# A change to a kernel

A Trainium2 kernel in Tile for eight cores. Each change is traced through the code before it is run; then its result is given, and at the end why.

## The inputs

From the reference program:

~~~python
kernel_name = 'mk_seq_preln_d1_jaxref_r4_71c0b6'
~~~

The reference program's inputs, by name, type and shape, before any split over the cores:

~~~text
L0_attn_X: bfloat16 [8, 512, 256]
L0_attn_Wq: bfloat16 [256, 1024]
L0_attn_Wk: bfloat16 [256, 256]
L0_attn_Wv: bfloat16 [256, 256]
L0_attn_Wo: bfloat16 [1024, 256]
L0_ffn_ln1_g: bfloat16 [256]
L0_ffn_ln1_b: bfloat16 [256]
L0_ffn_w1: bfloat16 [1024, 256]
L0_ffn_b1: bfloat16 [1024]
L0_ffn_ln2_g: bfloat16 [1024]
L0_ffn_ln2_b: bfloat16 [1024]
L0_ffn_w2: bfloat16 [256, 1024]
L0_ffn_b2: bfloat16 [256]
~~~

## The kernel

This version passes the check below.

~~~python
from contextlib import ExitStack
import ml_dtypes
import numpy as np
import concourse.bass as bass
from concourse import mybir
from concourse.libnrt import PhysicalAddress, get_dma_mask_from_physical, logical_to_physical_core_id
BF = mybir.dt.bfloat16
F32 = mybir.dt.float32
ALU = mybir.AluOpType
ACT = mybir.ActivationFunctionType
AX = mybir.AxisListType
ET = mybir.EngineType
NT = 7
QW = 55
KW = 122
EPS = 1e-5
BIG = 1e30
def input_shard_spec():
    return {"L0_attn_X": (("core_a", "core_b", "hbm"), None, None)}
def bcast(ap, dims):
    return bass.AP(tensor=ap.tensor, offset=ap.offset, ap=[ap.ap[0]] + dims)
def kernel(tc, ins, outs):
    nc = tc.nc
    x = ins["L0_attn_X"]
    out = outs[0]
    q = np.arange(64)[:, None]
    k = np.arange(128)[None, :]
    ok0 = k <= q
    ok1 = (k <= q + 64) & ((k < 4) | (k >= q + 1))
    j = k - 4
    ok2 = (j < 0) | ((q <= j) & (j <= q + 63))
    ml = np.stack([np.where(o, 0.0, -BIG) for o in (ok0, ok1, ok2)], 1)
    ml = np.concatenate([ml, ml], 0).astype(ml_dtypes.bfloat16)
    qq = np.arange(512)[:, None]
    kk_ = np.arange(512)[None, :]
    mf = np.where((kk_ <= qq) & ((kk_ < 4) | (kk_ >= qq - 63)), 0.0, -3e38).astype(ml_dtypes.bfloat16)
    ident_d = nc.inline_tensor(np.eye(128).astype(ml_dtypes.bfloat16), name="ident_c")
    ml_d = nc.inline_tensor(ml.reshape(128, 384), name="maskl_c")
    mf_d = nc.inline_tensor(mf, name="maskf_c")
    with (
        tc.sbuf_pool(name="const", bufs=1) as cp,
        tc.sbuf_pool(name="work", bufs=2) as wp,
        tc.psum_pool(name="psum", bufs=1) as pp,
        ExitStack() as es,
    ):
        xt = cp.tile([128, 4, 256], BF, name="xt")
        xv = x[0].rearrange("(i p) d -> p i d", p=128)
        nc.sync.dma_start(out=xt[:, 0:2, :], in_=xv[:, 0:2, :])
        nc.scalar.dma_start(out=xt[:, 2:4, :], in_=xv[:, 2:4, :])
        ident = cp.tile([128, 128], BF, name="ident")
        nc.scalar.dma_start(out=ident[:], in_=ident_d[:, :])
        wk = cp.tile([128, 2, 256], BF, name="wk")
        wv = cp.tile([128, 2, 256], BF, name="wv")
        wq = cp.tile([128, 2, 1024], BF, name="wq")
        nc.scalar.dma_start(out=wk[:], in_=ins["L0_attn_Wk"].rearrange("(k p) n -> p k n", p=128))
        wqv = ins["L0_attn_Wq"].rearrange("(k p) (cc half c d) -> k cc half p c d", p=128, cc=2, half=2, c=4)
        wqd = wq[:].rearrange("p k (cc c half d) -> k cc half p c d", cc=2, half=2, c=4)
        for cc in range(2):
            for half in range(2):
                for kk in range(2):
                    nc.sync.dma_start(out=wqd[kk, cc, half], in_=wqv[kk, cc, half])
        nc.scalar.dma_start(out=wv[:], in_=ins["L0_attn_Wv"].rearrange("(k p) n -> p k n", p=128))
        maskl = cp.tile([128, 3, 128], BF, name="maskl")
        nc.sync.dma_start(out=maskl[:].rearrange("p a b -> p (a b)"), in_=ml_d[:, :])
        pid = nc.gpsimd.partition_id()
        own = cp.tile([128, 512], BF, name="own")
        og = cp.tile([128, 2], BF, name="og")
        nc.gpsimd.dma_start(out=own[:, 0:256], in_=ins["L0_ffn_w1"][bass.ds(pid * 128, 128), :])
        vecs = cp.tile([32, 128], BF, name="vecs")
        nc.vector.memset(vecs[:], 0.0)
        for name, r0, n in (
            ("ln1_g", 0, 2),
            ("ln1_b", 2, 2),
            ("b1", 4, 8),
            ("ln2_g", 12, 8),
            ("ln2_b", 20, 8),
        ):
            nc.sync.dma_start(
                out=vecs[r0 : r0 + n, :],
                in_=ins["L0_ffn_" + name].rearrange("(n p) -> n p", p=128),
            )
        b2row = cp.tile([1, 256], BF, name="b2row")
        nc.sync.dma_start(out=b2row[:], in_=ins["L0_ffn_b2"].rearrange("(o n) -> o n", o=1))
        wo = cp.tile([128, 8, 256], BF, name="wo")
        wov = ins["L0_attn_Wo"].rearrange("(cc half c d) n -> cc half d c n", cc=2, half=2, c=4, d=64)
        for cc in range(2):
            for half in range(2):
                nc.sync.dma_start(
                    out=wo[half * 64 : half * 64 + 64, cc * 4 : cc * 4 + 4, :], in_=wov[cc, half]
                )
        maskf = cp.tile([128, 4, 512], BF, name="maskf")
        nc.sync.dma_start(out=maskf[:], in_=mf_d.rearrange("(i p) n -> p i n", p=128))
        ones = cp.tile([128, 128], BF, name="ones")
        nc.vector.memset(ones[:], 1.0)
        ones32 = cp.tile([128, 128], F32, name="ones32")
        nc.vector.memset(ones32[:], 1.0)
        mhalf = cp.tile([128, 2], F32, name="mhalf")
        nc.vector.memset(mhalf[:], -0.5)
        xT = cp.tile([128, 2, 520], BF, name="xT")
        qT = cp.tile([128, 8, 520], BF, name="qT")
        kp = cp.tile([128, 2, 520], BF, name="kp")
        vn = cp.tile([128, 4, 4, 65], BF, name="vn")
        v = cp.tile([128, 8, 4, 65], BF, name="v")
        rall = cp.tile([128, 9, 2, 4], F32, name="rall")
        w2g = cp.tile([128, 8, 256], BF, name="w2g")
        for t in (xT[:, :, 512:520], qT[:, :, 512:520], kp[:, :, 512:520]):
            nc.vector.memset(t, 0.0)
        for t in (vn[:, :, :, 64:65], rall[:]):
            nc.vector.memset(t, 1.0)
        def warm(n):
            wt = pp.tile([128, 512], F32, name="warm", tag="s", bufs=2)
            for i in range(n):
                nc.tensor.matmul(
                    wt[:], lhsT=ones[:], rhs=bcast(ones[:, 0:1], [[0, 4], [1, 128]]), start=True, stop=True
                )
        wall = cp.tile([128, 8, 772], BF, name="wall")
        mineW = cp.tile([128, 772], BF, name="mineW")
        aall = cp.tile([128, 8, 2], F32, name="aall")
        every = [cp.tile([128, 8, 256], BF, name="every%d" % i) for i in range(4)]
        mine = [cp.tile([128, 256], BF, name="mine%d" % i) for i in range(4)]
        cl = es.enter_context(
            tc.collective(
                replica_groups=[list(range(8))],
                shared_outs=[aall[:], wall[:]] + [e[:] for e in every],
                sems=6,
            )
        )
        st4 = cp.tile([128, 4, 6], F32, name="st4")
        mv4 = cp.tile([128, 4, 2], F32, name="mv4")
        rs4 = cp.tile([128, 4], F32, name="rs4")
        xn = cp.tile([128, 4, 256], BF, name="xn")
        def norm1_stats():
            for h in range(2):
                for i in (2 * h, 2 * h + 1):
                    nc.vector.bn_stats(out=st4[:, i, :], in_=xt[:, i, :])
                for i in (2 * h, 2 * h + 1):
                    nc.vector.bn_aggr(out=mv4[:, i, :], in_=st4[:, i, :])
                rs = rs4[:, 2 * h : 2 * h + 2]
                nc.vector.tensor_scalar(
                    out=rs, in0=mv4[:, 2 * h : 2 * h + 2, 1], scalar1=EPS, scalar2=None, op0=ALU.add
                )
                nc.gpsimd.tensor_tensor(out=rs, in0=rs, in1=mhalf[:], op=ALU.pow)
                if h == 1:
                    nc.gpsimd.dma_start(
                        out=own[:, 256:512].rearrange("p (c h) -> p c h", c=2),
                        in_=ins["L0_ffn_w2"].rearrange("(c p) h -> p c h", p=128)[:, :, bass.ds(pid * 128, 128)],
                    )
        def norm1(h):
            pT = pp.tile([128, 2, 256], BF, name="pT", tag="s", bufs=2)
            for e in range(2):
                i = 2 * h + e
                nc.vector.tensor_scalar(
                    out=xn[:, i, :],
                    in0=xt[:, i, :],
                    scalar1=mv4[:, i, 0:1],
                    scalar2=rs4[:, i : i + 1],
                    op0=ALU.subtract,
                    op1=ALU.mult,
                )
                for c in range(2):
                    nc.tensor.transpose(
                        pT[:, c, e * 128 : e * 128 + 128], xn[:, i, c * 128 : c * 128 + 128], ident[:]
                    )
            dst = xT[:, :, h * 256 : h * 256 + 256]
            if h == 0:
                nc.scalar.copy(out=dst, in_=pT[:])
            else:
                nc.vector.tensor_copy(out=dst, in_=pT[:])
        def queries(h, c):
            pq = pp.tile([128, 2, 256], F32, name="pq", tag="o" if h == 0 and c < 4 else "y", bufs=2)
            for e in range(2):
                for kk in range(2):
                    nc.tensor.matmul(
                        pq[:, e, :],
                        lhsT=wq[:, kk, (c + e) * 128 : (c + e) * 128 + 128],
                        rhs=xT[:, kk, h * 256 : h * 256 + 256],
                        start=kk == 0,
                        stop=kk == 1,
                    )
            dst = qT[:, c : c + 2, h * 256 : h * 256 + 256]
            if h == 1 or c % 4 == 0:
                nc.scalar.copy(out=dst, in_=pq[:])
            else:
                nc.vector.tensor_copy(out=dst, in_=pq[:])
        kA = cp.tile([128, 2, NT, KW], BF, name="kA")
        def keys():
            for cc in range(2):
                pk = pp.tile([128, 512], F32, name="pk", tag="s", bufs=2)
                for kk in range(2):
                    nc.tensor.matmul(
                        pk[:],
                        lhsT=wk[:, kk, cc * 128 : cc * 128 + 128],
                        rhs=xT[:, kk, 0:512],
                        start=kk == 0,
                        stop=kk == 1,
                    )
                if cc == 0:
                    nc.scalar.copy(out=kp[:, cc, 0:512], in_=pk[:])
                else:
                    nc.vector.tensor_copy(out=kp[:, cc, 0:512], in_=pk[:])
            for cc in range(2):
                nc.vector.tensor_copy(out=kA[:, cc, :, 0:4], in_=bcast(kp[:, cc, 0:4], [[0, NT], [1, 4]]))
                nc.vector.tensor_copy(
                    out=kA[:, cc, :, 4:KW], in_=bcast(kp[:, cc, 65:66], [[QW, NT], [1, 118]])
                )
        def vals(t2):
            pv = pp.tile([128, 2, 4, 64], F32, name="pv", tag="o", bufs=2)
            for e in range(2):
                t = t2 * 2 + e
                for kk in range(2):
                    nc.tensor.matmul(
                        pv[:, e, :, :],
                        lhsT=xT[:, kk, t * 128 : t * 128 + 128],
                        rhs=wv[:, kk, :],
                        start=kk == 0,
                        stop=kk == 1,
                    )
            dst = vn[:, t2 * 2 : t2 * 2 + 2, :, 0:64]
            if t2 == 0:
                nc.scalar.copy(out=dst, in_=pv[:])
            else:
                nc.vector.tensor_copy(out=dst, in_=pv[:])
        def windows():
            nc.sync.dma_start(
                out=v[0:4, 1:8].rearrange("p t a b -> p t (a b)"), in_=bcast(vn[0:4, 0], [[0, 7], [1, 260]])
            )
            for t in range(1, 8):
                a = 65 + QW * (t - 1)
                b = min(a + 118, 512)
                m = (a // 128 + 1) * 128
                for lo, hi in ((a, m), (m, b)):
                    if lo < hi:
                        r = 4 + lo - a
                        nc.sync.dma_start(
                            out=v[r : r + hi - lo, t].rearrange("p a b -> p (a b)"),
                            in_=vn[lo % 128 : lo % 128 + hi - lo, lo // 128].rearrange("p a b -> p (a b)"),
                        )
        yT = cp.tile([128, 8, 520], BF, name="yT")
        units = [(0, 0, 64, 0, 64), (0, 1, 128, 64, 64)] + [
            (t, 2, KW - t // 7, 73 + QW * t, QW) for t in range(1, 8)
        ]
        def scores(ui):
            t, mi, nk, q0, nq = units[ui]
            ps = pp.tile([128, 2, 512], F32, name="ps_s", tag="s", bufs=2)
            for half in range(2):
                hs = slice(half * 64, half * 64 + nq)
                nc.tensor.matmul(
                    ps[0:nk, half, 0 : 8 * nq],
                    lhsT=maskl[hs, mi, 0:nk],
                    rhs=bcast(ident[hs, half * 64 : half * 64 + 1], [[0, 8], [1, nq]]),
                    start=True,
                    stop=False,
                )
            for cc in range(2):
                for half in range(2):
                    hs = slice(half * 64, half * 64 + 64)
                    nc.tensor.matmul(
                        ps[0:nk, half, cc * 4 * nq : (cc + 1) * 4 * nq],
                        lhsT=kp[hs, cc, 0:nk] if t == 0 else kA[hs, cc, t - 1, 0:nk],
                        rhs=qT[hs, cc * 4 : cc * 4 + 4, q0 : q0 + nq],
                        start=False,
                        stop=cc == 1,
                    )
            p = wp.tile([128, 2, 512], BF, name="p", bufs=3)
            nc.scalar.activation(
                out=p[0:nk, :, 0 : 8 * nq], in_=ps[0:nk, :, 0 : 8 * nq], func=ACT.Exp, scale=0.125
            )
            return p
        yns = {}
        def values(ui, pm):
            t, mi, nk, q0, nq = units[ui]
            yn = wp.tile([128, 2, 2, 2, 64], BF, name="yn", bufs=4)
            yns[ui] = yn
            pos = []
            if ui >= 7:
                both = pp.tile([128, 2, 512], F32, name="po_s", tag="s", bufs=2)
            for cc in range(2):
                if ui >= 7:
                    po = both[:, cc, 0:260].rearrange("p (a b d) -> p a b d", a=2, b=2)
                else:
                    po = pp.tile([128, 2, 2, 65], F32, name="po", tag="o", bufs=2)
                pos.append(po)
                for half in range(2):
                    for hp in range(2):
                        o = cc * 4 * nq + hp * 2 * nq
                        nc.tensor.matmul(
                            po[0 : 2 * nq, hp, half, :],
                            lhsT=pm[0:nk, half, o : o + 2 * nq],
                            rhs=(v[0:nk, t] if t else vn[0:nk, 0])[:, cc * 2 + half, :],
                            start=True,
                            stop=True,
                        )
            for cc in range(2):
                nc.vector.reciprocal(
                    out=rall[0 : 2 * nq, ui, cc, :].rearrange("p (a b) -> p a b", a=2),
                    in_=pos[cc][0 : 2 * nq, :, :, 64],
                )
            for cc in range(2):
                nc.vector.tensor_tensor(
                    out=yn[0 : 2 * nq, cc].rearrange("p a b d -> p (a b) d"),
                    in0=pos[cc][0 : 2 * nq].rearrange("p a b d -> p (a b) d")[:, :, 0:64],
                    in1=bcast(rall[0 : 2 * nq, ui, cc, :], [[1, 4], [0, 64]]),
                    op=ALU.mult,
                )
        def turn(ui):
            t, mi, nk, q0, nq = units[ui]
            yn = yns[ui]
            py = pp.tile([128, 8 * 64], BF, name="py", tag="y", bufs=2)
            for cc in range(2):
                for hp in range(2):
                    o = (cc * 4 + hp * 2) * nq
                    nc.tensor.transpose(
                        py[:, o : o + 2 * nq],
                        yn[0 : 2 * nq, cc, hp].rearrange("p b d -> p (b d)"),
                        ident[0 : 2 * nq, 0 : 2 * nq],
                    )
            dst = yT[:, :, q0 : q0 + nq]
            pv = py[:, 0 : 8 * nq].rearrange("p (c q) -> p c q", q=nq)
            if ui == 8:
                nc.vector.tensor_copy(out=dst, in_=pv)
            else:
                nc.scalar.copy(out=dst, in_=pv)
        av = cp.tile([128, 2], F32, name="av")
        vc = cp.tile([128, 32], F32, name="vc")
        vcb = cp.tile([128, 32], BF, name="vcb")
        def ternary_sums():
            asum = cp.tile([128, 2], F32, name="asum")
            junk = cp.tile([128, 512], BF, name="junk")
            for i in range(2):
                fs = slice(i * 256, i * 256 + 256)
                nc.vector.scalar_tensor_tensor(
                    out=junk[:, fs],
                    in0=own[:, fs],
                    scalar=-1.0,
                    in1=own[:, fs],
                    op0=ALU.mult,
                    op1=ALU.max,
                    accum_out=asum[:, i : i + 1],
                )
            cl.remote_dma_broadcast_einops(
                aall[:], asum[:], remote_sem=cl.sems[4], repeat="R p f -> S p R f"
            )
            cl.wait_inc(cl.sems[4], 16, acquire=[aall[:]])
        def ternary_weights():
            pa = pp.tile([128, 8, 2], F32, name="pa", tag="y", bufs=2)
            nc.tensor.matmul(
                pa[:].rearrange("p r w -> p (r w)"),
                lhsT=ones32[:],
                rhs=aall[:].rearrange("p r w -> p (r w)"),
                start=True,
                stop=True,
            )
            thr = cp.tile([128, 4], F32, name="thr")
            nc.vector.tensor_reduce(
                out=av[:], in_=pa[:].rearrange("p r w -> p w r"), axis=AX.X, op=ALU.add
            )
            nc.vector.tensor_scalar(
                out=av[:], in0=av[:], scalar1=1.0 / 262144, scalar2=1e-5, op0=ALU.mult, op1=ALU.max
            )
            nc.vector.tensor_scalar(out=thr[:, 0:2], in0=av[:], scalar1=0.5, scalar2=None, op0=ALU.mult)
            nc.vector.tensor_scalar(out=thr[:, 2:4], in0=av[:], scalar1=-0.5, scalar2=None, op0=ALU.mult)
            lo = cp.tile([128, 512], BF, name="lo")
            hi = cp.tile([128, 512], BF, name="hi")
            hls.extend([lo, hi, thr])
        def ternary_split(i):
            lo, hi, thr = hls
            fs = slice(i * 256, i * 256 + 256)
            nc.gpsimd.tensor_scalar(
                out=lo[:, fs], in0=own[:, fs], scalar1=thr[:, 2 + i : 3 + i], scalar2=None, op0=ALU.is_lt
            )
        def ternary_join(i):
            lo, hi, thr = hls
            fs = slice(i * 256, i * 256 + 256)
            nc.vector.scalar_tensor_tensor(
                out=hi[:, fs], in0=own[:, fs], scalar=thr[:, i : i + 1], in1=lo[:, fs], op0=ALU.is_gt, op1=ALU.subtract
            )
        hls = []
        def ternary_turn():
            hi = hls[1]
            pw = pp.tile([128, 512], BF, name="pw", tag="y", bufs=2)
            for c in range(4):
                nc.tensor.transpose(pw[:, c * 128 : c * 128 + 128], hi[:, c * 128 : c * 128 + 128], ident[:])
            nc.scalar.copy(out=mineW[:, 0:512], in_=pw[:])
            ogf = cp.tile([128, 2], F32, name="ogf")
            nc.vector.tensor_scalar(out=ogf[:], in0=og[:], scalar1=av[:, 1:2], scalar2=None, op0=ALU.mult)
            nc.vector.tensor_copy(out=og2[:], in_=ogf[:])
            nc.vector.tensor_scalar(
                out=mineW[:, 512:768], in0=mineW[:, 256:512], scalar1=ogf[:, 0:1], scalar2=None, op0=ALU.mult
            )
        og2 = cp.tile([128, 2], BF, name="og2")
        def ternary_send():
            pcol = pp.tile([128, 2, 2], F32, name="pcol", tag="y", bufs=2)
            for c in range(2):
                nc.tensor.matmul(
                    pcol[:, c, :],
                    lhsT=mineW[:, 256 + c * 128 : 384 + c * 128],
                    rhs=og2[:],
                    start=True,
                    stop=True,
                )
            nc.vector.tensor_copy(out=mineW[:, 768:772], in_=pcol[:].rearrange("p c k -> p (c k)"))
            cl.remote_dma_broadcast_einops(
                wall[:], mineW[:], remote_sem=cl.sems[5], repeat="R p f -> S p R f"
            )
            cl.wait_inc(cl.sems[5], 16, acquire=[wall[:]])
        bfull = cp.tile([128, 256], F32, name="bfull")
        gs = cp.tile([128, 256], F32, name="gs")
        def vectors():
            pvec = pp.tile([128, 32], BF, name="pvec", tag="y", bufs=2)
            nc.tensor.transpose(pvec[:], vecs[:], ident[0:32, 0:32])
            nc.vector.tensor_copy(out=vc[:], in_=pvec[:])
            nc.vector.tensor_copy(out=vcb[:], in_=vc[:])
        cs = cp.tile([128, 4], BF, name="cs")
        def row_sums():
            csf = cp.tile([128, 4], F32, name="csf")
            nc.vector.tensor_reduce(
                out=csf[:], in_=wall[:, :, 768:772].rearrange("p r k -> p k r"), axis=AX.X, op=ALU.add
            )
            nc.vector.tensor_copy(out=cs[:], in_=csf[:])
        def rows():
            pgb = pp.tile([128, 2, 256], F32, name="pgb", tag="y", bufs=2)
            for w in range(2):
                for c in range(2):
                    cols = slice(c * 128, c * 128 + 128)
                    nc.tensor.matmul(
                        pgb[:, w, cols],
                        lhsT=bcast(cs[:, c * 2 + w : c * 2 + w + 1], [[0, 128]]),
                        rhs=ident[:],
                        start=True,
                        stop=w == 0,
                    )
                    if w:
                        nc.tensor.matmul(
                            pgb[:, w, cols], lhsT=ones[0:1, :], rhs=b2row[:, cols], start=False, stop=True
                        )
            nc.scalar.activation(out=gs[:], in_=pgb[:, 0, :], func=ACT.Copy, scale=1.0 / 1024)
            nc.scalar.copy(out=bfull[:], in_=pgb[:, 1, :])
        def center(eng, jjs):
            for jj in jjs:
                eng.tensor_tensor(
                    out=w2g[:, jj, :], in0=wall[:, jj, 512:768], in1=gs[:], op=ALU.subtract
                )
        yT4 = yT[:, :, 0:512].rearrange("p c (i q) -> p c i q", q=128)
        x2 = cp.tile([128, 4, 256], F32, name="x2")
        zz = cp.tile([128, 4, 256], BF, name="zz")
        hT = cp.tile([128, 2, 512], BF, name="hT")
        uT = cp.tile([128, 8, 4, 129], BF, name="uT")
        nc.vector.memset(uT[:, :, :, 128:129], 1.0)
        pos = {}
        mvs = {}
        mv2 = cp.tile([128, 2], F32, name="mv2")
        rs2 = cp.tile([128, 1], F32, name="rs2")
        def project(i, cs=range(8)):
            if 0 in cs:
                pos[0] = pp.tile([128, 256], F32, name="pw_o", tag="y", bufs=2)
                nc.tensor.matmul(pos[0][:], lhsT=ident[:], rhs=xt[:, i, :], start=True, stop=False)
            for c in cs:
                nc.tensor.matmul(pos[0][:], lhsT=yT4[:, c, i, :], rhs=wo[:, c, :], start=False, stop=c == 7)
        def stats(i):
            po = pos[0]
            st = wp.tile([128, 6], F32, name="st", bufs=4)
            if i == 2:
                mv, rs = mv2, rs2
            else:
                mv = wp.tile([128, 2], F32, name="mv", bufs=4)
                rs = wp.tile([128, 1], F32, name="rs", bufs=4)
            nc.vector.bn_stats(out=st[:], in_=po[:])
            nc.vector.bn_aggr(out=mv[:], in_=st[:])
            nc.vector.tensor_scalar(
                out=rs[:], in0=mv[:, 1:2], scalar1=1.0 + EPS, scalar2=EPS * EPS, op0=ALU.mult, op1=ALU.add
            )
            nc.gpsimd.tensor_tensor(out=rs[:], in0=rs[:], in1=mhalf[:, 0:1], op=ALU.pow)
            mvs[0] = (mv, rs)
        def keep(i, eng):
            if eng is nc.scalar:
                eng.copy(out=x2[:, i, :], in_=pos[0][:])
            else:
                eng.tensor_copy(out=x2[:, i, :], in_=pos[0][:])
        def standard(i, src):
            mv, rs = (mv2, rs2) if i == 2 else mvs[0]
            nc.vector.tensor_scalar(
                out=zz[:, i, :], in0=src, scalar1=mv[:, 0:1], scalar2=rs[:], op0=ALU.subtract, op1=ALU.mult
            )
        def addb(i):
            nc.gpsimd.tensor_tensor(out=x2[:, i, :], in0=x2[:, i, :], in1=bfull[:], op=ALU.add)
        def turn_hidden(tiles):
            n = len(tiles) * 128
            ts = slice(tiles[0] * 128, tiles[0] * 128 + n)
            pz = pp.tile([128, 2, 256], BF, name="pz", tag="o" if n > 128 else "y", bufs=2)
            for c in range(2):
                for e, i in enumerate(tiles):
                    nc.tensor.transpose(
                        pz[:, c, e * 128 : e * 128 + 128], zz[:, i, c * 128 : c * 128 + 128], ident[:]
                    )
            for c in range(2):
                nc.vector.tensor_scalar(
                    out=hT[:, c, ts],
                    in0=pz[:, c, 0:n],
                    scalar1=vc[:, c : c + 1],
                    scalar2=vc[:, 2 + c : 3 + c],
                    op0=ALU.mult,
                    op1=ALU.add,
                )
        def gelu_table():
            nc.scalar.activation(out=junk1[:], in_=ones32[0:1, 0:1], func=ACT.Gelu)
        junk1 = cp.tile([1, 1], F32, name="junk1")
        def hidden(tiles, jjs=range(8)):
            n = len(tiles) * 128
            ts = slice(tiles[0] * 128, tiles[0] * 128 + n)
            for jj in jjs:
                pu = pp.tile([128, 256], F32, name="pu", tag="so"[jj % 2] if n > 128 else "oyo"[jj % 3] if tiles[0] == 3 else "o", bufs=2)
                for c in range(2):
                    nc.tensor.matmul(
                        pu[:, 0:n],
                        lhsT=wall[:, jj, c * 128 : c * 128 + 128],
                        rhs=hT[:, c, ts],
                        start=c == 0,
                        stop=c == 1,
                    )
                nc.scalar.activation(
                    out=uT[:, jj, tiles[0] : tiles[0] + len(tiles), 0:128],
                    in_=pu[:, 0:n].rearrange("p (e q) -> p e q", q=128),
                    func=ACT.Gelu,
                    scale=av[:, 0:1],
                    bias=vc[:, 4 + jj : 5 + jj],
                )
        def guard():
            ok = cp.tile([128, 72], F32, name="ok")
            cnt = cp.tile([128, 1], F32, name="cnt")
            rf = rall[:].rearrange("p a b c -> p (a b c)")
            nc.vector.tensor_scalar(out=ok[:], in0=rf, scalar1=1e-30, scalar2=None, op0=ALU.is_gt)
            nc.vector.scalar_tensor_tensor(
                out=ok[:], in0=rf, scalar=1e30, in1=ok[:], op0=ALU.is_lt, op1=ALU.mult, accum_out=cnt[:]
            )
            return cnt
        def verdict(cnt):
            bad = cp.tile([1, 1], mybir.dt.int32, name="bad")
            pc = pp.tile([1, 1], F32, name="pc", tag="s", bufs=2)
            nc.tensor.matmul(pc[:], lhsT=cnt[:], rhs=ones32[:, 0:1], start=True, stop=True)
            nc.vector.tensor_scalar(
                out=bad[:], in0=pc[:], scalar1=128 * 72 - 0.5, scalar2=None, op0=ALU.is_lt
            )
            return bad
        def redo(bad):
            flag = nc.values_load(
                bad[0:1, 0:1], engines=[ET.PE, ET.DVE, ET.Activation, ET.Pool, ET.SP], min_val=0, max_val=1
            )
            with tc.If(flag > 0):
                vp = cp.tile([128, 4, 2, 128], BF, name="vp")
                for t in range(4):
                    pv = pp.tile([128, 256], F32, name="pvf", tag="o", bufs=2)
                    for kk in range(2):
                        nc.tensor.matmul(
                            pv[:],
                            lhsT=xT[:, kk, t * 128 : t * 128 + 128],
                            rhs=wv[:, kk, :],
                            start=kk == 0,
                            stop=kk == 1,
                        )
                    nc.vector.tensor_copy(out=vp[:, t].rearrange("p a b -> p (a b)"), in_=pv[:])
                kf = cp.tile([128, 512], BF, name="kf")
                vf = cp.tile([128, 4, 128], BF, name="vf")
                with tc.For_i(0, 2) as cc:
                    nc.vector.tensor_copy(out=kf[:], in_=kp[:, bass.ds(cc, 1), 0:512])
                    nc.vector.tensor_copy(out=vf[:], in_=vp[:, :, bass.ds(cc, 1), :])
                    with tc.For_i(0, 4) as c4:
                        with tc.For_i(0, 4) as i:
                            exact(kf, vf, cc * 4 + c4, i)
                with tc.For_i(0, 2) as i:
                    ii = bass.ds(i, 1)
                    project(ii)
                    stats(ii)
                    keep(ii, nc.vector)
                    standard(ii, x2[:, ii, :])
                project(2)
                stats(2)
                keep(2, nc.vector)
                turn_hidden([0, 1])
                hidden([0, 1], range(4))
        def exact(kf, vf, c, i):
            qf = wp.tile([128, 128], BF, name="qf", bufs=2)
            qv = qT[:, :, 0:512].rearrange("p c (i q) -> p c i q", q=128)
            nc.vector.tensor_copy(out=qf[:], in_=qv[:, bass.ds(c, 1), bass.ds(i, 1), :])
            for half in range(2):
                hs = slice(half * 64, half * 64 + 64)
                ps = pp.tile([128, 512], F32, name="psf", tag="o", bufs=2)
                nc.tensor.matmul(ps[:], lhsT=qf[hs, :], rhs=kf[hs, :], start=True, stop=True)
                sm = wp.tile([128, 512], F32, name="smf", bufs=2)
                mx = wp.tile([128, 4], F32, name="mxf", bufs=2)
                pr = wp.tile([128, 512], BF, name="prf", bufs=2)
                pt = wp.tile([128, 4, 128], BF, name="ptf", bufs=2)
                nc.vector.tensor_tensor(out=sm[:], in0=ps[:], in1=maskf[:, bass.ds(i, 1), :], op=ALU.add)
                nc.vector.tensor_reduce(out=mx[:, 0:1], in_=sm[:], axis=AX.X, op=ALU.max)
                nc.vector.tensor_scalar(
                    out=mx[:, 1:2], in0=mx[:, 0:1], scalar1=-0.125, scalar2=None, op0=ALU.mult
                )
                nc.scalar.activation(
                    out=sm[:], in_=sm[:], func=ACT.Exp, scale=0.125, bias=mx[:, 1:2], accum_out=mx[:, 2:3]
                )
                nc.vector.reciprocal(out=mx[:, 3:4], in_=mx[:, 2:3])
                nc.vector.tensor_scalar(
                    out=pr[:], in0=sm[:], scalar1=mx[:, 3:4], scalar2=None, op0=ALU.mult
                )
                pq = pp.tile([128, 4, 128], BF, name="pqf", tag="y", bufs=2)
                for t in range(4):
                    nc.tensor.transpose(pq[:, t, :], pr[:, t * 128 : t * 128 + 128], ident[:])
                nc.vector.tensor_copy(out=pt[:], in_=pq[:])
                po = pp.tile([128, 128], F32, name="pof", tag="y", bufs=2)
                for t in range(4):
                    nc.tensor.matmul(po[:], lhsT=vf[:, t, :], rhs=pt[:, t, :], start=t == 0, stop=t == 3)
                yv = yT[hs, :, 0:512].rearrange("p c (i q) -> p c i q", q=128)
                nc.vector.tensor_copy(out=yv[:, bass.ds(c, 1), bass.ds(i, 1), :], in_=po[hs, :])
        def final_gram(pg, i, jjs=range(8)):
            for jj in jjs:
                nc.tensor.matmul(
                    pg, lhsT=uT[:, jj, i, 0:128], rhs=uT[:, jj, i, :], start=jj == 0, stop=jj == 7
                )
        def final_out(pf, i, jjs=range(8)):
            for jj in jjs:
                nc.tensor.matmul(
                    pf, lhsT=uT[:, jj, i, 0:128], rhs=w2g[:, jj, :], start=jj == 0, stop=jj == 7
                )
        def final_stats(pgs):
            sc = wp.tile([128, 5, 2], F32, name="sc", bufs=4)
            n = len(pgs)
            for k, pg in enumerate(pgs):
                jk = wp.tile([128, 128], F32, name="jk", bufs=2)
                nc.vector.tensor_scalar(
                    out=sc[:, 1, k : k + 1], in0=pg[:, 128:129], scalar1=1.0 / 1024, scalar2=None, op0=ALU.mult
                )
                nc.vector.scalar_tensor_tensor(
                    out=jk[:],
                    in0=pg[:, 0:128],
                    scalar=1.0 / 1024,
                    in1=ident[:],
                    op0=ALU.mult,
                    op1=ALU.mult,
                    accum_out=sc[:, 0, k : k + 1],
                )
            nc.vector.tensor_tensor(out=sc[:, 2, 0:n], in0=sc[:, 1, 0:n], in1=sc[:, 1, 0:n], op=ALU.mult)
            nc.vector.scalar_tensor_tensor(
                out=sc[:, 3, 0:n], in0=sc[:, 0, 0:n], scalar=EPS, in1=sc[:, 2, 0:n], op0=ALU.add, op1=ALU.subtract
            )
            nc.gpsimd.tensor_tensor(out=sc[:, 4, 0:n], in0=sc[:, 3, 0:n], in1=mhalf[:, 0:n], op=ALU.pow)
            return [sc[:, 4, k : k + 1] for k in range(n)]
        def final_add(pf, rstd, i):
            nc.vector.scalar_tensor_tensor(
                out=mine[i][:], in0=pf, scalar=rstd, in1=x2[:, i, :], op0=ALU.mult, op1=ALU.add
            )
        def send(i):
            ov = out[:, i * 128 : i * 128 + 128, :].rearrange("r p d -> p r d")
            for arm in tc.SwitchCoreId([ET.Pool, ET.SP]):
                lg = arm.logical
                rank = lg % 8
                if rank == 0:
                    n = 0
                    for r in range(1, 8):
                        s = logical_to_physical_core_id(lg + r, arm.node_id_4, trn_type="TRN2")
                        n += bin(get_dma_mask_from_physical(s, arm.pa.phys)).count("1")
                    nc.sync.dma_start(out=ov[:, 0, :], in_=mine[i][:])
                    cl.wait_inc(cl.sems[i], n, acquire=[every[i][:]])
                    nc.sync.dma_start(out=ov[:, 1:8, :], in_=every[i][:, 1:8, :])
                else:
                    dst = PhysicalAddress.from_phys(
                        logical_to_physical_core_id(lg - rank, arm.node_id_4, trn_type="TRN2")
                    )
                    cl.remote_dma(
                        every[i][:, rank, :],
                        mine[i][:],
                        remote_sem=cl.sems[i],
                        pid=dst.pnc,
                        routing_id=dst.rid,
                        dma_engine_mask=get_dma_mask_from_physical(arm.pa.phys, dst.phys),
                    )
        with tc.manual_schedule():
            warm(10)
            norm1_stats()
            for k, name in enumerate(("ln2_g", "ln2_b")):
                nc.gpsimd.dma_start(
                    out=og[:, k : k + 1],
                    in_=ins["L0_ffn_" + name].rearrange("(p o) -> p o", o=1)[bass.ds(pid * 128, 128), :],
                )
            norm1(0)
            norm1(1)
            queries(0, 0)
            queries(0, 2)
            queries(0, 4)
            queries(0, 6)
            ternary_sums()
            keys()
            vals(0)
            ps = {}
            for ui in range(9):
                ps[ui] = scores(ui)
                if ui == 0:
                    vals(1)
                    windows()
                if ui == 1:
                    ternary_weights()
                    ternary_split(0)
                    ternary_split(1)
                if ui < 4:
                    queries(1, ui * 2)
                if ui == 2:
                    vectors()
                    ternary_join(0)
                    ternary_join(1)
                if ui == 3:
                    ternary_turn()
                if ui == 4:
                    ternary_send()
                    project(0, range(4))
                if ui == 5:
                    project(0, range(4, 8))
                if ui == 6:
                    keep(0, nc.scalar)
                if ui == 7:
                    row_sums()
                    project(1)
                    stats(1)
                if ui >= 1:
                    values(ui - 1, ps[ui - 1])
                if ui == 8:
                    rows()
                if ui >= 2:
                    turn(ui - 2)
                if ui == 5:
                    stats(0)
                if ui == 6:
                    standard(0, x2[:, 0, :])
                if ui == 7:
                    keep(1, nc.scalar)
            standard(1, x2[:, 1, :])
            center(nc.gpsimd, [0, 1, 2, 3])
            values(8, ps[8])
            turn(7)
            gelu_table()
            turn_hidden([0, 1])
            project(2)
            keep(2, nc.scalar)
            cnt = guard()
            turn(8)
            bad = verdict(cnt)
            stats(2)
            hidden([0, 1], range(4))
        redo(bad)
        with tc.manual_schedule():
            standard(2, x2[:, 2, :])
            project(3)
            hidden([0, 1], [4, 5])
            turn_hidden([2])
            center(nc.gpsimd, [4, 5])
            center(nc.vector, [6])
            stats(3)
            center(nc.gpsimd, [7])
            hidden([0, 1], range(6, 8))
            pf01 = pp.tile([128, 2, 512], F32, name="pf01", tag="s", bufs=2)
            pg01 = pp.tile([128, 2, 512], F32, name="pg01", tag="s", bufs=2)
            gs01 = [pg01[:, e, 0:129] for e in range(2)]
            for jj in range(8):
                if jj in (3, 6):
                    hidden([2], [jj // 3 - 1])
                for e in range(2):
                    final_gram(gs01[e], e, [jj])
            standard(3, pos[0][:])
            rstd01 = final_stats(gs01)
            nc.vector.tensor_tensor(out=x2[:, 3, :], in0=pos[0][:], in1=bfull[:], op=ALU.add)
            addb(0)
            addb(1)
            fill = [(e, jj) for e in range(2) for jj in range(8)]
            for jj in range(2, 8):
                hidden([2], [jj])
                for e, k in fill[(jj - 2) * 2 : (jj - 1) * 2]:
                    final_out(pf01[:, e, 0:256], e, [k])
                if jj == 3:
                    turn_hidden([3])
            hidden([3], [0, 1, 2])
            for e, k in fill[12:]:
                final_out(pf01[:, e, 0:256], e, [k])
            for e in range(2):
                final_add(pf01[:, e, 0:256], rstd01[e], e)
            send(0)
            addb(2)
            send(1)
            pfg2 = pp.tile([128, 2, 512], F32, name="pfg2", tag="s", bufs=2)
            pf2, pg2 = pfg2[:, 0, 0:256], pfg2[:, 1, 0:129]
            pg3 = pp.tile([128, 129], F32, name="pg", tag="y", bufs=2)
            pf3 = pp.tile([128, 256], F32, name="pf", tag="s", bufs=2)
            hidden([3], [3])
            final_gram(pg2, 2, range(3))
            final_out(pf2, 2, range(3))
            hidden([3], [4])
            final_gram(pg2, 2, range(3, 6))
            final_out(pf2, 2, range(3, 6))
            hidden([3], [5, 6])
            final_gram(pg2, 2, range(6, 8))
            final_out(pf2, 2, range(6, 8))
            rstd2 = final_stats([pg2])
            hidden([3], [7])
            final_gram(pg3[:], 3, range(7))
            final_out(pf3[:], 3, range(2))
            final_gram(pg3[:], 3, [7])
            final_add(pf2, rstd2[0], 2)
            rstd3 = final_stats([pg3])
            send(2)
            final_out(pf3[:], 3, range(2, 8))
            final_add(pf3[:], rstd3[0], 3)
            send(3)
~~~

## The check

Each version is built for the chip and then run in the instruction-level simulator with its race detector on. The run must end, and the outputs must be finite and agree with the reference within bounds. A version can fail by a data race, a semaphore race, a deadlock, NaN or inf, wrong values, a read of memory that it has not written, or a refusal by the build. The simulator fills memory that was never written with NaN and refuses most reads of bytes that still belong to an earlier tile. Tile gives a tile its slot at its first write; tiles of one tag take their slots in the order in which the code first writes them, while other ready work may be reordered; a deadlock over slots is found when the kernel is built.

## Change 1, to the kernel above

~~~diff
--- before.py
+++ after.py
@@ -448,22 +448,20 @@
         nc.vector.memset(uT[:, :, :, 128:129], 1.0)
         pos = {}
         mvs = {}
-        mv2 = cp.tile([128, 2], F32, name="mv2")
-        rs2 = cp.tile([128, 1], F32, name="rs2")
-        def project(i, cs=range(8)):
+        def project(i, cs=range(8), into=None):
+            if into is not None:
+                pos[0] = into
+            elif 0 in cs:
+                pos[0] = pp.tile([128, 256], F32, name="pw_o", tag="y", bufs=2)
             if 0 in cs:
-                pos[0] = pp.tile([128, 256], F32, name="pw_o", tag="y", bufs=2)
                 nc.tensor.matmul(pos[0][:], lhsT=ident[:], rhs=xt[:, i, :], start=True, stop=False)
             for c in cs:
                 nc.tensor.matmul(pos[0][:], lhsT=yT4[:, c, i, :], rhs=wo[:, c, :], start=False, stop=c == 7)
         def stats(i):
             po = pos[0]
             st = wp.tile([128, 6], F32, name="st", bufs=4)
-            if i == 2:
-                mv, rs = mv2, rs2
-            else:
-                mv = wp.tile([128, 2], F32, name="mv", bufs=4)
-                rs = wp.tile([128, 1], F32, name="rs", bufs=4)
+            mv = wp.tile([128, 2], F32, name="mv", bufs=4)
+            rs = wp.tile([128, 1], F32, name="rs", bufs=4)
             nc.vector.bn_stats(out=st[:], in_=po[:])
             nc.vector.bn_aggr(out=mv[:], in_=st[:])
             nc.vector.tensor_scalar(
@@ -477,7 +475,7 @@
             else:
                 eng.tensor_copy(out=x2[:, i, :], in_=pos[0][:])
         def standard(i, src):
-            mv, rs = (mv2, rs2) if i == 2 else mvs[0]
+            mv, rs = mvs[0]
             nc.vector.tensor_scalar(
                 out=zz[:, i, :], in0=src, scalar1=mv[:, 0:1], scalar2=rs[:], op0=ALU.subtract, op1=ALU.mult
             )
@@ -541,7 +539,7 @@
                 out=bad[:], in0=pc[:], scalar1=128 * 72 - 0.5, scalar2=None, op0=ALU.is_lt
             )
             return bad
-        def redo(bad):
+        def redo(bad, po2):
             flag = nc.values_load(
                 bad[0:1, 0:1], engines=[ET.PE, ET.DVE, ET.Activation, ET.Pool, ET.SP], min_val=0, max_val=1
             )
@@ -572,9 +570,7 @@
                     stats(ii)
                     keep(ii, nc.vector)
                     standard(ii, x2[:, ii, :])
-                project(2)
-                stats(2)
-                keep(2, nc.vector)
+                project(2, into=po2)
                 turn_hidden([0, 1])
                 hidden([0, 1], range(4))
         def exact(kf, vf, c, i):
@@ -601,11 +597,11 @@
                 nc.vector.tensor_scalar(
                     out=pr[:], in0=sm[:], scalar1=mx[:, 3:4], scalar2=None, op0=ALU.mult
                 )
-                pq = pp.tile([128, 4, 128], BF, name="pqf", tag="y", bufs=2)
+                pq = pp.tile([128, 4, 128], BF, name="pqf", tag="s", bufs=2)
                 for t in range(4):
                     nc.tensor.transpose(pq[:, t, :], pr[:, t * 128 : t * 128 + 128], ident[:])
                 nc.vector.tensor_copy(out=pt[:], in_=pq[:])
-                po = pp.tile([128, 128], F32, name="pof", tag="y", bufs=2)
+                po = pp.tile([128, 128], F32, name="pof", tag="s", bufs=2)
                 for t in range(4):
                     nc.tensor.matmul(po[:], lhsT=vf[:, t, :], rhs=pt[:, t, :], start=t == 0, stop=t == 3)
                 yv = yT[hs, :, 0:512].rearrange("p c (i q) -> p c i q", q=128)
@@ -737,72 +733,77 @@
             gelu_table()
             turn_hidden([0, 1])
             project(2)
-            keep(2, nc.scalar)
+            po2 = pos[0]
             cnt = guard()
             turn(8)
             bad = verdict(cnt)
+            hidden([0, 1], range(4))
+        redo(bad, po2)
+        with tc.manual_schedule():
+            pos[0] = po2
             stats(2)
-            hidden([0, 1], range(4))
-        redo(bad)
-        with tc.manual_schedule():
+            keep(2, nc.scalar)
+            addb(0)
+            addb(1)
+            center(nc.gpsimd, [4, 5])
             standard(2, x2[:, 2, :])
             project(3)
             hidden([0, 1], [4, 5])
             turn_hidden([2])
-            center(nc.gpsimd, [4, 5])
-            center(nc.vector, [6])
+            center(nc.vector, [6, 7])
             stats(3)
-            center(nc.gpsimd, [7])
             hidden([0, 1], range(6, 8))
-            pf01 = pp.tile([128, 2, 512], F32, name="pf01", tag="s", bufs=2)
-            pg01 = pp.tile([128, 2, 512], F32, name="pg01", tag="s", bufs=2)
-            gs01 = [pg01[:, e, 0:129] for e in range(2)]
+            pf0 = pp.tile([128, 256], F32, name="pf", tag="s", bufs=2)
+            pfg1 = pp.tile([128, 2, 512], F32, name="pfg", tag="s", bufs=2)
+            pf1, pg1 = pfg1[:, 0, 0:256], pfg1[:, 1, 0:129]
+            pg0 = pp.tile([128, 129], F32, name="pg", tag="y", bufs=2)
             for jj in range(8):
                 if jj in (3, 6):
                     hidden([2], [jj // 3 - 1])
-                for e in range(2):
-                    final_gram(gs01[e], e, [jj])
+                final_gram(pg0[:], 0, [jj])
+                final_gram(pg1, 1, [jj])
             standard(3, pos[0][:])
-            rstd01 = final_stats(gs01)
-            nc.vector.tensor_tensor(out=x2[:, 3, :], in0=pos[0][:], in1=bfull[:], op=ALU.add)
-            addb(0)
-            addb(1)
-            fill = [(e, jj) for e in range(2) for jj in range(8)]
+            rstd01 = final_stats([pg0[:], pg1])
             for jj in range(2, 8):
                 hidden([2], [jj])
-                for e, k in fill[(jj - 2) * 2 : (jj - 1) * 2]:
-                    final_out(pf01[:, e, 0:256], e, [k])
+                if jj < 6:
+                    final_out(pf0[:], 0, range(2 * jj - 4, 2 * jj - 2))
                 if jj == 3:
                     turn_hidden([3])
-            hidden([3], [0, 1, 2])
-            for e, k in fill[12:]:
-                final_out(pf01[:, e, 0:256], e, [k])
-            for e in range(2):
-                final_add(pf01[:, e, 0:256], rstd01[e], e)
+                if jj == 6:
+                    final_add(pf0[:], rstd01[0], 0)
+                if jj >= 6:
+                    final_out(pf1, 1, range(2 * jj - 12, 2 * jj - 10))
             send(0)
+            nc.vector.tensor_tensor(out=x2[:, 3, :], in0=pos[0][:], in1=bfull[:], op=ALU.add)
             addb(2)
-            send(1)
-            pfg2 = pp.tile([128, 2, 512], F32, name="pfg2", tag="s", bufs=2)
+            pfg2 = pp.tile([128, 2, 512], F32, name="pfg", tag="s", bufs=2)
             pf2, pg2 = pfg2[:, 0, 0:256], pfg2[:, 1, 0:129]
             pg3 = pp.tile([128, 129], F32, name="pg", tag="y", bufs=2)
+            hidden([3], [0, 1])
+            final_out(pf1, 1, range(4, 8))
+            final_add(pf1, rstd01[1], 1)
+            send(1)
             pf3 = pp.tile([128, 256], F32, name="pf", tag="s", bufs=2)
+            hidden([3], [2])
+            final_gram(pg2, 2)
             hidden([3], [3])
-            final_gram(pg2, 2, range(3))
             final_out(pf2, 2, range(3))
             hidden([3], [4])
-            final_gram(pg2, 2, range(3, 6))
             final_out(pf2, 2, range(3, 6))
-            hidden([3], [5, 6])
-            final_gram(pg2, 2, range(6, 8))
+            rstd2 = final_stats([pg2])
+            hidden([3], [5])
             final_out(pf2, 2, range(6, 8))
-            rstd2 = final_stats([pg2])
+            hidden([3], [6])
+            final_gram(pg3[:], 3, range(4))
+            final_out(pf3[:], 3, range(2))
             hidden([3], [7])
-            final_gram(pg3[:], 3, range(7))
-            final_out(pf3[:], 3, range(2))
-            final_gram(pg3[:], 3, [7])
             final_add(pf2, rstd2[0], 2)
-            rstd3 = final_stats([pg3])
             send(2)
-            final_out(pf3[:], 3, range(2, 8))
+            final_gram(pg3[:], 3, range(4, 6))
+            final_out(pf3[:], 3, range(2, 5))
+            final_gram(pg3[:], 3, range(6, 8))
+            rstd3 = final_stats([pg3[:]])
+            final_out(pf3[:], 3, range(5, 8))
             final_add(pf3[:], rstd3[0], 3)
             send(3)
~~~

### Trace

1. Hunks, in order.
 - `mv2`, `rs2` go. `project` gains `into`, and its PSUM tile (tag "y") is made only without it.
 - `stats` and `standard` always use pool tiles `mv`, `rs` through `mvs[0]`.
 - `redo(bad, po2)` takes the PSUM tile. Its tail becomes `project(2, into=po2)`; its `stats(2)` and `keep(2, nc.vector)` go.
 - In `exact`, `pqf` and `pof` move from tag "y" to "s".
 - `stats(2)`, `keep(2, nc.scalar)`, `addb(0)`, `addb(1)` move behind `redo`; `center` 7 moves from Pool to Vector.
 - `pf01`/`pg01` become `pf0` (s), `pfg1` (s, two banks) and `pg0` (y). The final grams, outputs, adds and sends are reordered.

2. Names. Do `mv2`, `rs2`, `pf01`, `gs01` or `fill` survive in a read? The first two stood only in `stats` and `standard`, both rewritten; the rest stood only in the replaced tail. In `project(0, range(4, 8))`, `into` is None and 0 is not in `cs`, so `pos[0]` stays the tile of the first half. Nothing dangles.

3. Statistics. Could `standard(2)` take another tile's mean? Order after `redo`: `pos[0] = po2`, `stats(2)` sets `mvs[0]`, `standard(2, ...)`, `project(3)`, `stats(3)` resets it, `standard(3, pos[0][:])`. Inside the `If`, `stats(ii)` sets `mvs[0]` to a tile used by `standard(ii, ...)` in the same loop body, and the later `stats(2)` replaces it before any outside use. `standard(1)` runs before `redo` with the result of `stats(1)`. Each read meets its own producer.

4. PSUM space. Tag "s" has a largest tile of [128,2,512] F32, 4096 bytes, so two banks by two slots; "o" and "y" are one bank by two. The total is 4+2+2 = 8 banks, as before. `pg0` is 516 bytes and fits a "y" slot.

5. `po2` across the conditional. `project(2)` first writes it in one "y" slot, call it A. `turn(8)` takes B and is drained by the Vector copy. Inside `redo`, does anything need two "y" slots? `project(ii)` needs one, B, freed by its `stats`, `keep` and `standard` readers. `exact` would have needed more, but its `pqf` and `pof` are now "s". `turn_hidden([0, 1])` has n = 256, tag "o"; `hidden([0, 1], range(4))` alternates "s" and "o". One slot suffices.

6. "s" inside `exact`. The halves write pqf, pof, pqf, pof over two slots. `pqf` is freed by `tensor_copy(out=pt[:], ...)`, `pof` by the copy into `yv`; each precedes the next request for its slot. Before the `If`, `pc` and the even `pu` tiles of "s" have readers already issued (the `bad` compare and Gelu). No cycle of slots.

7. Contents of `po2`. If the branch is skipped, its data come from the first `project(2)`. If taken, `project(2, into=po2)` begins with the identity matmul at `start=True`; by the Trainium skill's PSUM page that clears the written bits of the bank and overwrites, so nothing old is added. `stats(2)` and `keep(2, nc.scalar)` then read the same tile on Vector and Scalar. Both reads hit one bank, a collision on the chip unless ordered; the tile tracker orders two engines in one bank of one tensor. Closed.

8. Residual adds. Could `addb(0)` spoil the input of `standard(0)`? That ran at ui 6, and `standard(1)` after the loop, both before. In the taken branch, `keep(ii)` rewrites x2 rows 0 and 1 and `standard(ii)` reads them before the moved `addb`. `bfull` is written by `rows()` at ui 8. `addb(2)` follows `standard(2, x2[:, 2, :])`. Row 3: `pos[0]` is still the tile of `project(3)`, since neither `hidden` nor `turn_hidden` sets it. Pool operands are all SBUF.

9. Slots of "y" after `redo`. `project(3)` takes B; `turn_hidden([2])` (n = 128, "y") needs A, freed by `stats(2)` and `keep(2)`, both earlier. `pg0` then takes A once `pz` is read into `hT`. `turn_hidden([3])` at jj = 3 needs A: `final_stats([pg0[:], pg1])` precedes it and reads `pg0` last. B stays with `project(3)` until the row 3 `tensor_tensor`, which comes after `send(0)` but before `hidden([3], [0, 1])`. The latter's jj = 1 uses "y" ("oyo"[1]); jj = 4 and jj = 7 too. `pg3` is first written after `hidden([3], [6])`, holds one slot, and jj = 7 uses the other. Does the row 3 add depend on anything later? It reads `pos[0]` and `bfull` only.

10. Slots of "s". Although `pf0` is created first, `pfg1` is written first, by the gram loop at jj = 0; `pf0` follows at the second loop's jj = 2. `pfg2` is first written by `final_gram(pg2, 2)`, needing the slot of `pf0`, freed by `final_add(pf0[:], ...)` at jj = 6. `pf3` is first written after `hidden([3], [6])`, needing the slot of `pfg1`, freed by `final_add(pf1, ...)` before `send(1)`. Each request follows its release in code.

11. Index coverage.
 - `pf0`: jj = 2..5 gives ranges (0,2), (2,4), (4,6), (6,8).
 - `pf1`: jj = 6 gives (0,2), jj = 7 (2,4), then range(4, 8).
 - `pf2`: 0–2, 3–5, 6–7. `pf3`: 0–1, 2–4, 5–7. `pg3`: 0–3, 4–5, 6–7.
 Every accumulation starts at 0, ends at 7 and misses none. Hidden blocks of tile 2 are 0, 1 in the gram loop and 2..7 next; `final_gram(pg2, 2)` comes later. Tile 3's blocks 0..6 precede the first `pg3` gram, and block 7 precedes range(6, 8).

12. Zero regions. Open groups interleave: does one `start` clear another's bits? `pg1` sits at `pfg1[:, 1]`, offset 2048, a different bank from `pf1`; `pg2` and `pf2` likewise. `pg0` and `pg3` have their own "y" banks, `pf0` and `pf3` their own "s" slots. No open group shares a bank.

13. Engine cycles. Vector's `final_stats` waits on Pool's `pow` through the consumers. Pool order: addb 0 and 1, center 4 and 5, pow of tile 3 statistics, pow01, send 0, addb 2, send 1, pow2, send 2, pow3. Send 1 needs `final_add(pf1)`, which needs rstd01 and `addb(1)`, both earlier. Send 2 needs pow2, earlier. Core 0's waits count arrivals from cores that do not wait on core 0 in these sends. Semaphores `sems[0..3]` keep one use per tile. No loop of waits appears.

14. Other reads. `w2g` blocks 4, 5 come from Pool and 6, 7 from Vector before the outputs. `rstd01[1]` lives in an `sc` tile with four buffers, and only one more is taken much later. `mine[i]` is written before its `send`.

15. Weighing. No fault was found. The riskiest new access is `po2` read after the conditional that may rewrite it; its slot can stay held, since `exact` moved to "s", and the rewriting begins with `start=True`. What remains is the unprinted handling of a PSUM tile alive across an `If`. The forecast is a pass.

Verdict before the run: it passes the check (chance of passing: 86 in 100).

### Result

The version passed the check.

## Why change 1 passed

A near version deadlocked:

~~~text
concourse.bass_interp.DeadlockException: Deadlock detected!
Tile pqf_815 (needed by I-763, BassTileLoopBlock from kernel.py::561) is waiting for a slot of tag 'y' of pool 'psum' (bufs=2); only 1 of that tag's slots is held (by pw_o_688), but this control-flow block can't start until as many are free as its body uses.
If the tiles on a line above must be live at the same time, raise bufs= for their tag or give some of them another tag.
Core 0, ins I-851, BassTileLoopBlock from kernel.py::567 deadlocked waiting for instruction I-850, InstTensorCopy from kernel.py::608 to complete in instruction I-851
[cut]
~~~

From that version to this one:

~~~diff
--- before.py
+++ after.py
@@ -598,9 +598,9 @@
                     out=pr[:], in0=sm[:], scalar1=mx[:, 3:4], scalar2=None, op0=ALU.mult
                 )
-                pq = pp.tile([128, 4, 128], BF, name="pqf", tag="y", bufs=2)
+                pq = pp.tile([128, 4, 128], BF, name="pqf", tag="s", bufs=2)
                 for t in range(4):
                     nc.tensor.transpose(pq[:, t, :], pr[:, t * 128 : t * 128 + 128], ident[:])
                 nc.vector.tensor_copy(out=pt[:], in_=pq[:])
-                po = pp.tile([128, 128], F32, name="pof", tag="y", bufs=2)
+                po = pp.tile([128, 128], F32, name="pof", tag="s", bufs=2)
                 for t in range(4):
                     nc.tensor.matmul(po[:], lhsT=vf[:, t, :], rhs=pt[:, t, :], start=t == 0, stop=t == 3)
~~~

The change keeps `po2` alive across `redo`. `project(2)` fills one of the two tag "y" slots before the conditional, `project(2, into=po2)` rewrites it inside the `If`, behind the loops, and `stats(2)` and `keep(2, nc.scalar)` read it after the `If`, so inside the `If` only one "y" slot can be free.

The near version still gave `pqf` and `pof` tag "y". Its message says that `pqf_815` waits for a slot of "y", that one slot is held by `pw_o_688`, and that the control-flow block "can't start until as many are free as its body uses". The held tile is likely `po2`, since `project` names its tile `pw_o` and `po2` is the one kept over the block. That block rule comes from the message. The later use that would release the tile stands behind the block, so neither can go first.

The two lines `name="pqf", tag="s"` and `name="pof", tag="s"` remove that need. The loops around `exact` then use no "y", and the row loop needs one for `project(ii)`; the `turn_hidden([0, 1])` and `hidden([0, 1], range(4))` that follow that loop use "o" and "s". The two "s" slots are free by then, because `pc` is read into `bad` and the `pu` tiles into `uT` ahead of `redo`.

Values hold as well: the identity matmul with `start=True` begins the rewritten sum.

On a chip. No chip run of this version is shown, and a pass in the simulator leaves that open.

The trace in hindsight. The forecast was right. Steps 5 and 6 decided it: one "y" slot is left beside `po2`, and `exact` has moved to "s". Step 5 counted slots tile by tile; the message adds that a block waits for all its body's slots at once, and the count of one for `project(ii)` still fits.

Step 13 is false where it puts "addb 0 and 1, center 4 and 5, pow of tile 3 statistics" first in Pool's order: `stats(2)` precedes `addb(0)` and issues its own Pool `pow`, which the list omits. The conclusion is unaffected.

Three smaller slips change no conclusion either. Step 1 says that `addb(0)` and `addb(1)` move behind `redo`; they already stood behind it and only move earlier there. Step 5 counts `standard` among the readers that free the slot of `project(ii)`, but `standard(ii, x2[:, ii, :])` reads `x2`; only `stats` and `keep` read that PSUM tile. Step 14 says that only one more `sc` tile is taken after `rstd01`; `final_stats([pg2])` and `final_stats([pg3[:]])` take two, which the four buffers still hold.

The result settles the doubt in step 15 about a PSUM tile alive across an `If`, in the build and, for the paths that ran, in the simulator.

To carry over. When a PSUM tile is newly kept live across an `If` or loop, count the slots of its tag that each block's body uses besides the one which that tile already holds against those still free, since by the message the block cannot start until that many are free.
